# A change to a kernel

A Trainium2 kernel in raw Bass. Each change is traced through the code before it is run; then its result is given, and at the end why.

## The inputs

From the reference program:

~~~python
kernel_name = 'mk_gnn_ffn_d1_gnn_r8_7a2eb6'
~~~

The reference program's inputs, by name, type and shape:

~~~text
x: float32 [1250, 1024]
src: int32 [40000]
dst: int32 [40000]
L0_gnn_W_self0: float32 [1024, 1024]
L0_gnn_W_neigh0: float32 [1024, 1024]
L0_gnn_b0: float32 [1024]
L0_gnn_W_self1: float32 [1024, 1024]
L0_gnn_W_neigh1: float32 [1024, 1024]
L0_gnn_b1: float32 [1024]
L0_ffn_rw1: float32 [1024, 1024]
L0_ffn_rb1: float32 [1024]
L0_ffn_rw2: float32 [1024, 8]
L0_ffn_rb2: float32 [8]
L0_ffn_ew1: float32 [8, 1024, 256]
L0_ffn_eb1: float32 [8, 256]
L0_ffn_ew2: float32 [8, 256, 1024]
L0_ffn_eb2: float32 [8, 1024]
~~~

## The kernel

This version passes the check below. Parts that the changes do not touch are left out, as marked.

~~~python
from contextlib import ExitStack
import concourse.bass as bass
from concourse import mybir
F32 = mybir.dt.float32
F32R = mybir.dt.float32r
BF16 = mybir.dt.bfloat16
F16 = mybir.dt.float16
I32 = mybir.dt.int32
U16 = mybir.dt.uint16
ALU = mybir.AluOpType
ACT = mybir.ActivationFunctionType
AX = mybir.AxisListType
ds = bass.ds
N = 1250
D = 1024
P = 125
NT = N // P
KT = D // 128
E = 40000
NCH = E // P
G = 4
W = 25
NW = N // W
KW = NT * W
SPAN = 1024
# ... lines 26 to 31 stand in the diff
HID = 256
TOP = 2
M = 256
# ... lines 35 to 41 stand in the diff
    deepest = max(lag for lag, _ in stages)
    loops = (n - deepest - 1) // 2
    def plain(t):
        for lag, part in stages:
            if 0 <= t - lag < n:
# ... lines 47 to 49 left out
    with e.Fori(0, loops) as r:
# ... lines 51 to 58 left out
def build(nc, I, out):
    ctx = ExitStack()
    with ctx:
        prog = {k: [] for k in ("sync", "scalar", "vector", "gpsimd", "tensor")}
        def on(engine):
            return prog[engine].append
        def sem(name):
            return ctx.enter_context(nc.semaphore(name))
        top = nc.sbuf_base + (-nc.sbuf_base) % 32
        R_H, R_A, R_ACC, R_SLAB, R_WORK = (top + x for x in (0, 80000, 130016, 155040, 179616))
        R_CONST = R_WORK + 25344
        class Region:
            def __init__(self, at):
                self.at = at
# ... lines 73 to 79 left out
        C = Region(R_CONST)
        ident = C("ident", [128, 128], F32)
        ones = C("ones", [128, 128], F32)
        bias = C("bias", [128, 3, KT], F32)
        ones_r = C("ones_r", [P, 128], F32R)
        rw2 = C("rw2", [128, KT, NX], F32)
        mv = C("mv", [P, 2, 2], F32)
        stats = C("stats", [P, 2, 2, 6], F32)
        rstd = C("rstd", [P, 2, 4], F32)
        epst = C("epst", [128, 1], F32)
        logit = C("logit", [P, NT, NX], F32)
        flagi = C("flagi", [1, 8], I32)
        H = Region(R_H)
        h_hi = H("h_hi", [128, KT, N], F32R)
        h_lo = H("h_lo", [128, KT, N], F32R)
        adj = Region(R_A)("adj", [P, NT, N], F32R)
        adj_f = adj[:].bitcast(F32)
        S = Region(R_WORK)
        src_hot = S("src_hot", [P, 2, G, P], BF16)
        key_hot = S("key_hot", [P, 2, G, KW], BF16)
        seq_i = S("seq_i", [P, KW], I32)
        seq16 = S("seq16", [P, KW], F16)
        dcol = S("dcol", [P, NCH], F32)
        scol = S("scol", [P, NCH + G], F32)
        key = S("key", [P, NCH + G], F32)
# ... lines 105 to 107 left out
        junk = S("junk", [P, NCH], F32)
        src_now = S("src_now", [P, 2, G], F32)
        key_now = S("key_now", [P, 2, G], F32)
        counted = S("counted", [P, 2, KW], F32)
# ... lines 112 to 115 left out
        window = S("window", [P, FAST], F32)
        earlier = S("earlier", [NW, NW], F32)
        differ = S("differ", [NW, NW], F32)
        edge_i = S("edge_i", [NW, 1], I32)
        col = S("col", [P, 16], F32)
# ... lines 121 to 128 left out
        tabc = S("tabc", [1, FAST], I32)
        L = Region(R_ACC)
        xn = L("xn", [P, 2, D], F32)
        xin = L("xin", [P, 2, D], F32)
        L = Region(R_SLAB)
        w_raw = L("w_raw", [128, 2, KT, 128], F32)
        w_hi = L("w_hi", [128, 2, KT, 128], F32R)
        w_lo = L("w_lo", [128, 2, KT, 128], F32R)
        L = Region(R_WORK)
        yT = L("yT", [128, N], F32)
        self_part = L("self_part", [128, N], F32)
        dinv_row = L("dinv_row", [128, N], F32)
        y_hi = L("y_hi", [P, NT, 128], F32R)
        y_lo = L("y_lo", [P, NT, 128], F32R)
        L = Region(R_ACC)
# ... lines 144 to 150 stand in the diff
        rb2b = S("rb2b", [P, NX], F32)
        eb1c = S("eb1c", [128, NX * HK], F32)
        ids_i = S("ids_i", [128, NS * SUB], I32)
        id_now = S("id_now", [128, 2, SUB], I32)
        slot_now = S("slot_now", [P, 2, TOP], I32)
# ... lines 156 to 160 left out
        before = S("before", [P, P], F32)
# ... lines 162 to 174 left out
        first = S("first", [P, NX], F32)
# ... lines 176 to 194 left out
        gate_T = S("gate_T", [NX, N], F32)
        eb2 = S("eb2", [NX, D], F32)
        assert S.at <= R_WORK
        S = Region(R_WORK)
        o_rows = S("o_rows", [128, 2, SUB, D], F32)
        assert S.at <= R_CONST
        S = Region(R_H)
        pick = S("pick", [P, 2, TOP, D], F32)
        r_rows = S("r_rows", [P, 2, D], F32)
# ... lines 204 to 210 stand in the diff
        s_id = sem("s_id")
        s_rb2 = sem("s_rb2")
        s_ones = sem("s_ones")
        s_none = sem("s_none")
        s_small = [sem(f"s_small{i}") for i in range(6)]
        def wait_apart(e, sem, value):
            e.wait_ge(sem, value)
            e.sem_inc(s_none, 1)
        @on("gpsimd")
        def _(e):
            e.memset(ident[:], 0.0).then_inc(s_id, 1)
# ... lines 222 to 227 left out
        def _(e):
            e.dma_start(s_rows[:], I["src"].rearrange("(t p n) -> p t n", p=80, n=P)).then_inc(s_small[1], 16)
            for b, name in enumerate(("L0_gnn_b0", "L0_gnn_b1", "L0_ffn_rb1")):
                e.dma_start(bias[:, b, :], I[name].rearrange("(k p) -> p k", p=128),
                            allow_slow_non_contiguous=True).then_inc(s_small[3 + b], 16)
# ... lines 233 to 237 left out
        s_etp = sem("s_etp")
# ... lines 239 to 241 left out
        def _(e):
            e.dma_start(d_rows[:], I["dst"].rearrange("(t p n) -> p t n", p=80, n=P)).then_inc(s_small[0], 16)
            e.dma_start(d_seq[:], I["dst"].rearrange("(p n) -> p n", p=P)).then_inc(s_seq, 16)
            e.wait_ge(s_dn, 1)
            e.dma_start(d_next[0:P - 1, :], I["dst"][1:1 + (P - 1) * NCH].rearrange("(p n) -> p n", p=P - 1)).then_inc(s_next, 16)
            e.dma_start(d_next[P - 1:P, 0:NCH - 1], I["dst"][1 + (P - 1) * NCH:E].rearrange("(p n) -> p n", p=1)).then_inc(s_next, 16)
# ... lines 248 to 263 left out
        def _(e):
# ... lines 265 to 269 left out
            def link(ins):
                n[0] += 1
                ins.then_inc(s_tb, 1)
                e.wait_ge(s_tb, n[0])
# ... lines 274 to 305 left out
            e.sem_inc(s_ecast, 1)
            e.wait_ge(s_etp, 5)
            link(e.tensor_copy(dd, ps[0:NW, 4, 8:9]))
            link(e.tensor_scalar(past[:], step_n[0:NW, :], first_, None, ALU.is_ge))
            link(e.tensor_scalar(past_d[:], past[:], dd, None, ALU.mult))
            e.sem_inc(s_ecast, 1)
            e.wait_ge(s_next, 32)
            e.wait_ge(s_seq, 16)
            link(e.tensor_tensor(junk[:], d_seq[:], d_next[:], ALU.is_gt))
            link(e.tensor_reduce(col[:, 8:9], junk[:], AX.X, ALU.add))
            e.sem_inc(s_ecast, 1)
# ... lines 317 to 327 stand in the diff
        @on("tensor")
        def _(e):
            e.wait_ge(s_id, 2)
            e.wait_ge(s_ones, 1)
            def turn(i, rows):
                e.wait_ge(s_ecast, i + 1)
                for t in range(4):
                    mm = e.transpose(ps[0:P, i, 80 * t:80 * t + 80], rows[:, t, :], ident[0:80, 0:80])
                mm.then_inc(s_etp, 1)
            turn(0, d_rowf)
            e.wait_ge(s_tb, 1)
            for bank, row in ((2, 0), (3, P - 1)):
                mm = e.matmul(ps[0:NW, bank, 0:NCH], ident[0:P, row:row + 1].to_broadcast([P, NW]), dcol[:],
# ... lines 341 to 354 left out
        def split_slab(e, u, loaded, value, done):
            wait_apart(e, loaded, value)
            e.tensor_copy(w_hi[:, u, :, :], w_raw[:, u, :, :]).then_inc(done, 1)
        def rest_slab(e, u, done, value):
            e.wait_ge(done, value)
            e.tensor_tensor(w_lo[:, u, :, :], w_raw[:, u, :, :], w_hi[:, u, :, :].bitcast(F32), ALU.subtract).then_inc(done, 1)
        def product(e, bank, u, wait, full):
            for c, (a, w) in enumerate(COLS):
                wait(c)
                passes = ((w_hi, h_hi), (w_hi, h_lo), (w_lo, h_hi))
                n = 0
                for k in range(KT):
                    for wt, ht in passes:
                        n += 1
                        mm = e.matmul(ps[:, bank + c, 0:w], wt[:, u, k, :], ht[:, k, a:a + w],
# ... lines 370 to 376 stand in the diff
            w_ok = [sem(f"{tag}_wok{u}") for u in range(2)]
            @on("sync")
            def _(e):
                loadable(e)
                for u, w in enumerate((w_neigh, w_self)):
                    e.dma_start(w_raw[:, u, :, :], view(w)[:, :, 0:128]).then_inc(w_in[u], 16)
# ... lines 383 to 394 stand in the diff
            x_in = [sem(f"{tag}_in{u}") for u in range(2)]
            st = sem(f"{tag}_st")
            sq = sem(f"{tag}_sq")
            xr = sem(f"{tag}_xr")
            tp = sem(f"{tag}_tp")
            hi = sem(f"{tag}_hi")
            lo = sem(f"{tag}_lo")
            t_st = [sem(f"{tag}_ts{u}") for u in range(2)] if kept is not None else []
            sm = sem(f"{tag}_sm") if kept is not None else None
            @on("sync")
            def _(e):
                free(e)
                e.sem_inc(xr, 2)
                def load(i, u):
                    e.dma_start(rows(i, u), src[ds(i * P, P), :]).then_inc(x_in[u], 16)
                def store(i, u):
                    e.wait_ge(xr, i + 3)
                    e.dma_start(t_out[ds(i * P, P), :], xn[:, u, :]).then_inc(t_st[u], 16)
# ... lines 413 to 477 left out
            def _(e):
# ... lines 479 to 481 left out
                def head(i, u, q):
                    e.wait_ge(xr, i + 3)
                    for g in range(2):
# ... lines 485 to 488 left out
                        mm.then_inc(tp, 1)
                pipeline(e, NT, (0, head))
            if kept is not None:
                @on("gpsimd")
                def _(e):
                    def add(i, u, q):
                        e.wait_ge(xr, i + 3)
                        e.tensor_tensor(rows(i, u), rows(i, u), xn[:, u, :], ALU.add).then_inc(sm, 1)
                    pipeline(e, NT, (0, add))
            return dict(lo=(lo, 2 * NT + 4), t_st=t_st, sm=(sm, NT + 2))
        ln0 = layer_norm("ln0", I["x"], lambda e: None)
        s_az = sem("s_az")
        s_acc = sem("s_acc")
# ... lines 502 to 589 stand in the diff
        def sums(e, ones_, adj_):
            for c, (a, w) in enumerate(COLS):
                for k in range(NT):
                    mm = e.matmul(ps[:, 3 + c, 0:w], ones_, adj_[:, k, a:a + w], start=(k == 0), stop=(k == NT - 1))
                mm.then_inc(s_deg, 1)
# ... lines 595 to 600 stand in the diff
            with e.If(big):
                sums(e, ones[0:P, :], adj_f)
            with e.Else():
                e.sem_inc(s_deg, 3)
        @on("vector")
        def _(e):
            for c, (a, w) in enumerate(COLS):
                e.wait_ge(s_deg, c + 1)
                e.tensor_reduce(col[0:1, 10 + c:11 + c], ps[0:1, 3 + c, 0:w], AX.X, ALU.max).then_inc(s_big, 1)
            e.wait_ge(s_big, 3)
            e.tensor_reduce(col[0:1, 13:14], col[0:1, 10:13], AX.X, ALU.max).then_inc(s_big, 1)
            e.wait_ge(s_big, 4)
            e.tensor_scalar(col[0:1, 14:15], col[0:1, 13:14], EXACT, None, ALU.is_ge).then_inc(s_big, 1)
            e.wait_ge(s_big, 5)
# ... lines 615 to 624 stand in the diff
            agg_out = sem(f"{tag}_aggout")
            t_full = sem(f"{tag}_tfull")
            t_hi = sem(f"{tag}_thi")
            t_free = sem(f"{tag}_tfree")
            sp_free = sem(f"{tag}_spfree")
            u_done = sem(f"{tag}_udone")
# ... lines 631 to 637 stand in the diff
            def _(e):
                with e.Fori(1, KT) as m:
                    for u, w in enumerate((w_neigh, w_self)):
                        e.wait_ge(w_ok[u], 2 * m)
                        e.dma_start(w_raw[:, u, :, :], view(w)[:, :, ds(m * 128, 128)]).then_inc(w_in[u], 16)
            @on("gpsimd")
            def _(e):
                with e.Fori(1, KT) as m:
                    for u, full, n in ((0, x_full, 3 * m), (1, z_full, 6 * m - 3)):
                        e.wait_ge(full, n)
                        split_slab(e, u, w_in[u], 16 * m + 16, w_ok[u])
                        rest_slab(e, u, w_ok[u], 2 * m + 1)
# ... lines 650 to 656 stand in the diff
                def neigh(m):
                    e.wait_ge(w_ok[0], 2 * m + 2)
                    product(e, 0, 0, lambda c: e.wait_ge(x_free, 3 * m + c + 1), x_full)
                def own(m):
                    e.wait_ge(w_ok[1], 2 * m + 2)
                    product(e, 3, 1, lambda c: e.wait_ge(agg_out, 3 * m + c + 1), z_full)
                def turn(n0, source, partitions, width):
                    for g, (t, n) in enumerate(GROUPS):
                        e.wait_ge(t_free, n0 + g // 2)
                        for i in range(n):
# ... lines 667 to 717 stand in the diff
                        e.activation(yT[:, a:a + w], ps[:, c, 0:w], ACT.Copy).then_inc(x_free, 1)
                def own(m):
                    for c, (a, w) in enumerate(COLS):
                        e.wait_ge(z_full, 6 * m + c + 1)
                        wait_apart(e, sp_free, 3 * m + c + 1)
                        e.activation(self_part[:, a:a + w], ps[:, 3 + c, 0:w], ACT.Identity,
                                     bias=bias[:, b, ds(m, 1)]).then_inc(own_out, 1)
                def high(m):
                    for g, (t, n) in enumerate(GROUPS):
                        e.wait_ge(t_full, T * m + g + 1)
# ... lines 728 to 750 stand in the diff
                step(0, first=True)
# ... lines 752 to 759 stand in the diff
                def low(m):
                    for g, (t, n) in enumerate(GROUPS):
                        e.wait_ge(t_hi, 3 * m + g + 1)
# ... lines 763 to 770 stand in the diff
                        e.wait_ge(agg_out, 3 * m + c + 1 + 3)
                        e.tensor_tensor(layer_out[:, a:a + w], layer_out[:, a:a + w], self_part[:, a:a + w], ALU.add)\
                            .then_inc(u_done, 1)
                        e.wait_ge(u_done, 3 * m + c + 1)
                        e.sem_inc(sp_free, 1)
                def residual(m):
                    e.wait_ge(x_in, 16 * m + 16)
                    e.wait_ge(st, 16 * m + 16)
                    for g, (t, n) in enumerate(GROUPS):
                        e.wait_ge(t_full, T * m + 3 + g + 1)
                        e.tensor_tensor(x2_slab[:, t:t + n, :], ps[0:P, 6 + g % 2, 0:128 * n].rearrange("p (k n) -> p k n", k=n),
# ... lines 782 to 842 stand in the diff
        rw1_view = I["L0_ffn_rw1"].rearrange("(k p) n -> p k n", p=128)
        @on("sync")
        def _(e):
            e.dma_start(rw2[:], I["L0_ffn_rw2"].rearrange("(k p) n -> p k n", p=128)).then_inc(s_small[2], 16)
            for u in range(2):
                e.wait_ge(l1["w_ok"][u], 2 * KT)
                e.dma_start(w_raw[:, u, :, :], rw1_view[:, :, 128 * u:128 * u + 128]).then_inc(r_in[u], 16)
        @on("gpsimd")
        def _(e):
            e.wait_ge(l1["z_full"][0], 6 * (KT - 1) + 3)
            for u in range(2):
                split_slab(e, u, r_in[u], 16, r_ok)
                rest_slab(e, u, r_ok, 2 * u + 1)
# ... lines 856 to 862 left out
        def _(e):
            with e.Fori(1, KT // 2) as q:
                for u in range(2):
                    e.wait_ge(r_ok, 4 * q + 2 * u - 2)
                    e.dma_start(w_raw[:, u, :, :], rw1_view[:, :, ds(q * 256 + 128 * u, 128)]).then_inc(r_in[u], 16)
        @on("gpsimd")
        def _(e):
            with e.Fori(1, KT // 2) as q:
                for u in range(2):
                    e.wait_ge(r_full, 6 * q + 3 * u)
                    split_slab(e, u, r_in[u], 16 * q + 16, r_ok)
                    rest_slab(e, u, r_ok, 4 * q + 2 * u + 1)
# ... lines 875 to 908 left out
        def _(e):
            normed(e)
            e.memset(hidden[:, 0, :], 0.0).then_inc(r_zero, 1)
            e.wait_ge(r_log, KT + 2)
        b_st = sem("b_st")
        @on("sync")
        def _(e):
            e.wait_ge(*ln2["sm"])
            e.dma_start(r_d.rearrange("(t p) n -> p t n", p=P), x2_all[:]).then_inc(b_st, 16)
# ... lines 918 to 954 left out
            def link(ins):
                n[0] += 1
                ins.then_inc(g_v, 1)
                e.wait_ge(g_v, n[0])
# ... lines 959 to 1139 left out
        bank = lambda g: ps[:, g % 2, :].rearrange("p (k n) -> p k n", k=2)
# ... lines 1141 to 1152 left out
            def rows(s, u, q, groups=range(4)):
                for g in groups:
                    e.wait_ge(m_tx, 4 * s + g + 1 + 8)
                    e.activation(group(xt_hi, u, g), bank(g), ACT.Copy).then_inc(m_xhi, 1)
# ... lines 1157 to 1184 left out
            def rows(s, u, q, groups=range(4)):
                for g in groups:
                    e.wait_ge(m_xhi, 4 * s + g + 1)
                    e.tensor_tensor(group(xt_lo, u, g), bank(g), group(xt_hi, u, g).bitcast(F32), ALU.subtract).then_inc(m_xlo, 1)
# ... lines 1189 to 1275 left out
                def _(e, parts=parts):
                    for part in parts:
                        part(e)
# ... lines 1279 to 1295 left out
~~~

## The check

Each version is built for the chip and then run in the instruction-level simulator with its race detector on. The run must end, and the outputs must be finite and agree with the reference within bounds. A version can fail by a data race, a semaphore race, a deadlock, NaN or inf, wrong values, a read of memory that it has not written, or a refusal by the build. The simulator fills memory that was never written with NaN and refuses most reads of bytes that still belong to an earlier tile. The race detector takes semaphore waits and drains, with what follows from them, as order. Queue order serves between TensorE's matmuls and transposes, except in the row-tile case below; on another engine it does not order a compute instruction's write after an earlier compute instruction's read, whatever the distance. It also counts as data races, when nothing orders them, two engines on one PSUM bank and 32-partition quadrant, reads included; two matmuls from different row tiles of one tiling mode into one bank and quadrant; and two Pool instructions in which different Q7 cores both read or both write the same 16 partitions, the cores being counted from each operand's start partition. A wait on an engine's compute instruction covers its earlier compute instructions. Most reads of SBUF or PSUM bytes last written under another tensor's name are refused, padding included.

## Change 1, to the kernel above

~~~diff
--- before.py
+++ after.py
@@ -26,6 +26,8 @@
 EXACT = 4096.0
 FAST = NCH // G + NW
 ROUNDS = NCH // G
+SLOTS = 2 * KT
+LEAD = 2
 GROUPS = ((0, 4), (4, 4), (8, 2))
 COLS = ((0, 418), (418, 416), (834, 416))
 NX = 8
@@ -35,7 +37,6 @@
 NS = (TOP * N + NX * (M - 1)) // M
 SUB = M // 128
 HK = HID // 128
-H_IN = 4
 EPS = 1e-5
 ROUND = 1.5 * 2.0 ** 23
 def pipeline(e, n, *stages):
@@ -144,7 +145,11 @@
         layer_out = L("layer_out", [128, N], F32)
         x_slab = L("x_slab", [P, NT, 128], F32)
         x2_slab = L("x2_slab", [P, NT, 128], F32)
-        h_in = Region(R_ACC + 5024)("h_in", [128, H_IN, N], F32)
+        L = Region(R_ACC)
+        yT0 = L("yT0", [128, N], F32)
+        self0 = L("self0", [128, N], F32)
+        y_hi0 = L("y_hi0", [P, NT, 128], F32R)
+        y_lo0 = L("y_lo0", [P, NT, 128], F32R)
         x2_all = Region(R_A)("x2_all", [P, NT, D], F32)
         hidden = Region(R_ACC + 8192)("hidden", [128, 2, N], F32)
         S = Region(R_CONST + 3072)
@@ -204,7 +209,8 @@
         y_rows = S("y_rows", [P, 2, D], F32)
         ps = ctx.enter_context(nc.psum_tensor("ps", [128, 8, 512], F32))
         o_d = nc.dram_tensor("o_d", (NS * M, D), F32, kind="Internal").ap()
-        h1_d = nc.dram_tensor("h1_d", (KT, 128, N), F32, kind="Internal").ap()
+        y_d = nc.dram_tensor("y_d", (KT, 2, P, NT, 128), F32R, kind="Internal").ap()
+        self_d = nc.dram_tensor("self_d", (KT, 128, N), F32, kind="Internal").ap()
         x2_d = nc.dram_tensor("x2_d", (N, D), F32, kind="Internal").ap()
         t_d = nc.dram_tensor("t_d", (N, D), F32, kind="Internal").ap()
         r_d = nc.dram_tensor("r_d", (N, D), F32, kind="Internal").ap()
@@ -317,11 +323,13 @@
             e.wait_ge(s_etp, 6)
             link(e.tensor_scalar(window[:], ps[0:P, 5, 0:FAST], -float(SPAN), float(SPAN), ALU.mult, ALU.add))
             link(e.tensor_scalar(tabj[:], ps[0:1, 5, 0:FAST], 1.0, None, ALU.subtract))
+            e.wait_ge(s_etp, 7)
+            link(e.tensor_scalar(col[0:1, 14:15], ps[0:1, 4, 16:17], 0.0, None, ALU.is_gt))
+            link(e.tensor_copy(flagi[:, 0:1], col[0:1, 14:15]))
+            link(e.tensor_scalar(col[0:1, 13:14], col[0:1, 14:15], float(NCH), None, ALU.mult))
             link(e.scalar_tensor_tensor(out=junk[0:1, 0:FAST], in0=step_n[0:1, :], scalar=float(G),
                                         in1=ps[0:1, 5, 256:256 + FAST], op0=ALU.mult, op1=ALU.add))
-            link(e.tensor_scalar(tabc[:], junk[0:1, 0:FAST], float(NCH), None, ALU.min))
-            e.wait_ge(s_etp, 7)
-            link(e.tensor_scalar(flagi[:, 0:1], ps[0:1, 4, 16:17], 0.0, None, ALU.is_equal))
+            link(e.tensor_scalar(tabc[:], junk[0:1, 0:FAST], col[0:1, 13:14], float(NCH), ALU.max, ALU.min))
             link(e.memset(col[:, 9:10], 0.0))
             link(e.memset(col[:, 15:16], -float(SPAN)))
             e.tensor_copy(ones_r[:], ones[0:P, :]).then_inc(s_tab, 1)
@@ -370,7 +378,7 @@
                                       start=(n == 1), stop=(n == 3 * KT))
                 mm.then_inc(full, 1)
         view = lambda w: w.rearrange("(k p) n -> p k n", p=128)
-        def first_slabs(tag, w_self, w_neigh, loadable, splittable):
+        def first_slabs(tag, w_self, w_neigh, loadable, splittable, split=2):
             x_full = sem(f"{tag}_xfull")
             z_full = sem(f"{tag}_zfull")
             w_in = [sem(f"{tag}_win{u}") for u in range(2)]
@@ -383,12 +391,12 @@
             @on("gpsimd")
             def _(e):
                 splittable(e)
-                for u in range(2):
+                for u in range(split):
                     split_slab(e, u, w_in[u], 16, w_ok[u])
                     rest_slab(e, u, w_ok[u], 1)
             return w_self, w_neigh, x_full, z_full, w_in, w_ok
         nothing = lambda e: None
-        slabs0 = first_slabs("l0", I["L0_gnn_W_self0"], I["L0_gnn_W_neigh0"], nothing, nothing)
+        slabs0 = first_slabs("l0", I["L0_gnn_W_self0"], I["L0_gnn_W_neigh0"], nothing, nothing, 1)
         def layer_norm(tag, src, free, t_out=None, kept=None):
             rows = (lambda i, u: kept[:, ds(i, 1), :].rearrange("p a n -> p (a n)")) if kept is not None else \
                 (lambda i, u: xin[:, u, :])
@@ -502,88 +510,204 @@
         @on("gpsimd")
         def _(e):
             e.memset(adj_f, 0.0).then_inc(s_az, 1)
-        now = sem("now")
-        hot = sem("hot")
-        prod = sem("prod")
-        out_ = sem("out_")
-        took = sem("took")
-        moved = sem("moved")
         class Counts:
-            def scalar(e, n, u, c, base):
-                wait_apart(e, hot, n + 1)
+            def __init__(self, tag):
+                self.now = sem(f"{tag}_now")
+                self.hot = sem(f"{tag}_hot")
+                self.prod = sem(f"{tag}_prod")
+                self.out = sem(f"{tag}_out")
+                self.took = sem(f"{tag}_took")
+            def start(self, e):
+                e.sem_inc(self.hot, 2)
+                e.sem_inc(self.prod, 2)
+                e.sem_inc(self.out, 1)
+                e.sem_inc(self.took, 2)
+            def place(self, e, n, u, c, base):
+                wait_apart(e, self.hot, n + 1)
                 e.activation(src_now[:, u, :], scol[:, ds(c, G)], ACT.Copy)
-                e.activation(key_now[:, u, :], key[:, ds(c, G)], ACT.Identity, bias=base).then_inc(now, 1)
-            def evict(e, n, u):
-                e.wait_ge(took, n + 1)
-                wait_apart(e, prod, n + 3)
-                e.activation(counted[:, u, :], ps[0:P, u, 0:KW], ACT.Copy).then_inc(out_, 1)
-            def vector(e, n, u):
-                e.wait_ge(now, n + 1)
-                e.wait_ge(prod, n + 1)
+                e.activation(key_now[:, u, :], key[:, ds(c, G)], ACT.Identity, bias=base).then_inc(self.now, 1)
+            def evict(self, e, n, u):
+                e.wait_ge(self.took, n + 1)
+                wait_apart(e, self.prod, n + 3)
+                e.activation(counted[:, u, :], ps[0:P, 6, 0:KW], ACT.Copy).then_inc(self.out, 1)
+            def rows(self, e, n, u):
+                e.wait_ge(self.now, n + 1)
+                e.wait_ge(self.prod, n + 1)
                 for g in range(G):
                     e.tensor_scalar(src_hot[:, u, g, :], seq16[:, 0:P], src_now[:, u, g:g + 1], None, ALU.is_equal)
                 for g in range(G):
                     ins = e.tensor_scalar(key_hot[:, u, g, :], seq16[:], key_now[:, u, g:g + 1], None, ALU.is_equal)
-                ins.then_inc(hot, 1)
-            def tensor(e, n, u):
-                e.wait_ge(hot, n + 3)
-                e.wait_ge(out_, n + 1)
+                ins.then_inc(self.hot, 1)
+            def multiply(self, e, n, u):
+                e.wait_ge(self.hot, n + 3)
+                e.wait_ge(self.out, n + 1)
                 for g in range(G):
-                    mm = e.matmul(ps[0:P, u, 0:KW], src_hot[:, u, g, :], key_hot[:, u, g, :], start=(g == 0), stop=(g == G - 1))
-                mm.then_inc(prod, 1)
-            def gpsimd(e, n, u, j):
-                e.wait_ge(out_, n + 3)
-                wait_apart(e, took, n + 2)
+                    mm = e.matmul(ps[0:P, 6, 0:KW], src_hot[:, u, g, :], key_hot[:, u, g, :], start=(g == 0), stop=(g == G - 1))
+                mm.then_inc(self.prod, 1)
+            def add(self, e, n, u, j):
+                e.wait_ge(self.out, n + 2)
+                wait_apart(e, self.took, n + 2)
                 cols = adj_f[:, :, ds(j * W, W)]
-                e.tensor_tensor(cols, counted[:, u, :].rearrange("p (t w) -> p t w", t=NT), cols, ALU.add).then_inc(took, 1)
+                e.tensor_tensor(cols, counted[:, u, :].rearrange("p (t w) -> p t w", t=NT), cols, ALU.add).then_inc(self.took, 1)
         def window_of(e, s):
             return e.value_load(tabj[0:1, ds(s, 1)], min_val=0, max_val=NW - 1)
         def chunk_of(e, s):
             return e.value_load(tabc[0:1, ds(s, 1)], min_val=0, max_val=NCH)
-        def fast(engine, e):
-            pipeline(e, FAST, *dict(
-                scalar=((0, lambda s, u, q: Counts.scalar(e, s, u, chunk_of(e, s), window[:, ds(s, 1)])),
-                        (2, lambda s, u, q: Counts.evict(e, s, u))),
-                vector=((0, lambda s, u, q: Counts.vector(e, s, u)),),
-                tensor=((0, lambda s, u, q: Counts.tensor(e, s, u)),),
-                gpsimd=((0, lambda s, u, q: Counts.gpsimd(e, s, u, window_of(e, s))),))[engine])
-        def full(engine, e):
-            base = col[:, 9:10]
-            with e.Fori(0, NW) as j:
-                n = j * ROUNDS
-                pipeline(e, ROUNDS, *dict(
-                    scalar=((0, lambda s, u, q: Counts.scalar(e, n + s, u, s * G, base)),
-                            (2, lambda s, u, q: Counts.evict(e, n + s, u))),
-                    vector=((0, lambda s, u, q: Counts.vector(e, n + s, u)),),
-                    tensor=((0, lambda s, u, q: Counts.tensor(e, n + s, u)),),
-                    gpsimd=((0, lambda s, u, q: Counts.gpsimd(e, n + s, u, j)),))[engine])
-                if engine == "scalar":
-                    wait_apart(e, now, n + ROUNDS)
-                    e.activation(base, base, ACT.Identity, bias=col[:, 15:16]).then_inc(moved, 1)
-                    e.wait_ge(moved, j + 1)
-        def both(engine):
+        moved = sem("moved")
+        any_order, by_order = Counts("any"), Counts("sorted")
+        def unsorted(engine):
             @on(engine)
             def _(e):
                 e.wait_ge(s_tab, 1)
                 e.wait_ge(s_az, 1)
                 if engine == "tensor":
-                    e.sem_inc(hot, 2)
-                    e.sem_inc(prod, 2)
-                    e.sem_inc(out_, 2)
-                    e.sem_inc(took, 2)
+                    any_order.start(e)
+                    by_order.start(e)
+                base = col[:, 9:10]
                 flag = e.value_load(flagi[0:1, 0:1], min_val=0, max_val=1)
                 with e.If(flag):
-                    fast(engine, e)
+                    with e.Fori(0, NW) as j:
+                        n = j * ROUNDS
+                        pipeline(e, ROUNDS, *dict(
+                            scalar=((0, lambda s, u, q: any_order.place(e, n + s, u, s * G, base)),
+                                    (2, lambda s, u, q: any_order.evict(e, n + s, u))),
+                            vector=((0, lambda s, u, q: any_order.rows(e, n + s, u)),),
+                            tensor=((0, lambda s, u, q: any_order.multiply(e, n + s, u)),),
+                            gpsimd=((0, lambda s, u, q: any_order.add(e, n + s, u, j)),))[engine])
+                        if engine == "scalar":
+                            wait_apart(e, any_order.now, n + ROUNDS)
+                            e.activation(base, base, ACT.Identity, bias=col[:, 15:16]).then_inc(moved, 1)
+                            e.wait_ge(moved, j + 1)
                     if engine == "gpsimd":
-                        e.wait_ge(took, FAST + 2)
+                        e.wait_ge(any_order.took, NW * ROUNDS + 2)
                 with e.Else():
-                    full(engine, e)
-                    if engine == "gpsimd":
-                        e.wait_ge(took, NW * ROUNDS + 2)
-                if engine == "gpsimd":
-                    e.sem_inc(s_acc, 1)
+                    e.sem_inc(s_none, 1)
         for engine in ("scalar", "vector", "gpsimd", "tensor"):
-            both(engine)
+            unsorted(engine)
+        assert FAST == SLOTS * KT + LEAD
+        _, _, x_full, z_full, w_in, w_ok = slabs0
+        x_free = sem("x_free")
+        own_out = sem("own_out")
+        t_full = sem("t_full")
+        t_hi = sem("t_hi")
+        t_free = sem("t_free")
+        y_st = sem("y_st")
+        TURNS = {9: 0, 12: 1, 15: 2}
+        def high_group(e, g, out):
+            t, n = GROUPS[g]
+            return out[:, t:t + n, :], ps[0:P, 7, 0:128 * n].rearrange("p (k n) -> p k n", k=n)
+        def tiles(e, body):
+            with e.Fori(0, KT - 1) as m:
+                body(m, False)
+            body(KT - 1, True)
+        @on("tensor")
+        def _(e):
+            e.wait_ge(*ln0["lo"])
+            e.sem_inc(x_free, 3)
+            e.sem_inc(own_out, 3)
+            e.sem_inc(z_full, 3)
+            e.sem_inc(t_free, 1)
+            def body(m, last):
+                for t in range(SLOTS):
+                    own, k = divmod(t, KT)
+                    if k == 0:
+                        e.wait_ge(w_ok[own], 2 * m + 2)
+                    for p, (wt, ht) in enumerate(((w_hi, h_hi), (w_hi, h_lo), (w_lo, h_hi))):
+                        for c, (a, w) in enumerate(COLS):
+                            if k == 0 and p == 0:
+                                e.wait_ge((x_free, own_out)[own], 3 * m + c + 1)
+                            mm = e.matmul(ps[:, 3 * own + c, 0:w], wt[:, own, k, :], ht[:, k, a:a + w],
+                                          start=(k == 0 and p == 0), stop=(k == KT - 1 and p == 2))
+                            if k == KT - 1 and p == 2:
+                                mm.then_inc((x_full, z_full)[own], 1)
+                    if t in TURNS:
+                        g = TURNS[t]
+                        e.wait_ge(x_free, 3 * m + 6)
+                        e.wait_ge(t_free, 3 * m + g + 1)
+                        i0, n = GROUPS[g]
+                        for i in range(n):
+                            mm = e.transpose(ps[0:P, 7, 128 * i:128 * i + 128], yT0[:, P * (i0 + i):P * (i0 + i + 1)], ident[:])
+                        mm.then_inc(t_full, 1)
+                    by_order.multiply(e, SLOTS * m + t, t % 2)
+            tiles(e, body)
+            for n in range(SLOTS * KT, FAST):
+                by_order.multiply(e, n, n % 2)
+        @on("scalar")
+        def _(e):
+            e.wait_ge(s_small[3], 16)
+            e.wait_ge(*ln0["lo"])
+            def place(s, u):
+                by_order.place(e, s, u, chunk_of(e, s), window[:, ds(s, 1)])
+            for s in range(LEAD):
+                place(s, s % 2)
+            def body(m, last):
+                for t in range(SLOTS):
+                    place(SLOTS * m + t + LEAD, t % 2)
+                    by_order.evict(e, SLOTS * m + t, t % 2)
+                    if t == KT - 1:
+                        for c, (a, w) in enumerate(COLS):
+                            e.wait_ge(x_full, 3 * m + c + 1)
+                            e.activation(yT0[:, a:a + w], ps[:, c, 0:w], ACT.Copy).then_inc(x_free, 1)
+                    if t in TURNS:
+                        if TURNS[t] == 0:
+                            e.wait_ge(y_st, 48 * m + 16)
+                        e.wait_ge(t_full, 3 * m + TURNS[t] + 1)
+                        to, bank = high_group(e, TURNS[t], y_hi0)
+                        e.activation(to, bank, ACT.Copy).then_inc(t_hi, 1)
+                    if t == SLOTS - 1:
+                        for c, (a, w) in enumerate(COLS):
+                            wait_apart(e, z_full, 3 * m + c + 1 + 3)
+                            e.activation(self0[:, a:a + w], ps[:, 3 + c, 0:w], ACT.Identity,
+                                         bias=bias[:, 0, ds(m, 1)]).then_inc(own_out, 1)
+            tiles(e, body)
+            for n in range(SLOTS * KT, FAST):
+                by_order.evict(e, n, n % 2)
+        @on("vector")
+        def _(e):
+            for s in range(LEAD):
+                by_order.rows(e, s, s % 2)
+            def body(m, last):
+                for t in range(SLOTS):
+                    by_order.rows(e, SLOTS * m + t + LEAD, t % 2)
+                    if t in TURNS:
+                        e.wait_ge(t_hi, 3 * m + TURNS[t] + 1)
+                        to, bank = high_group(e, TURNS[t], y_lo0)
+                        e.tensor_tensor(to, bank, high_group(e, TURNS[t], y_hi0)[0].bitcast(F32),
+                                        ALU.subtract).then_inc(t_free, 1)
+            tiles(e, body)
+        @on("gpsimd")
+        def _(e):
+            def body(m, last):
+                for t in range(SLOTS):
+                    s = SLOTS * m + t
+                    by_order.add(e, s, t % 2, window_of(e, s))
+                    if t == 1:
+                        e.wait_ge(z_full, 3 * m + 3)
+                        split_slab(e, 1, w_in[1], 16 * m + 16, w_ok[1])
+                    if t == 4:
+                        rest_slab(e, 1, w_ok[1], 2 * m + 1)
+                    if t == KT + 1 and not last:
+                        e.wait_ge(x_full, 3 * m + 3)
+                        split_slab(e, 0, w_in[0], 16 * m + 32, w_ok[0])
+                    if t == KT + 4 and not last:
+                        rest_slab(e, 0, w_ok[0], 2 * m + 3)
+            tiles(e, body)
+            for n in range(SLOTS * KT, FAST):
+                by_order.add(e, n, n % 2, window_of(e, n))
+            e.wait_ge(by_order.took, FAST + 2)
+            e.sem_inc(s_acc, 1)
+        @on("sync")
+        def _(e):
+            e.sem_inc(y_st, 16)
+            with e.Fori(1, KT) as m:
+                for u, w in enumerate((I["L0_gnn_W_neigh0"], I["L0_gnn_W_self0"])):
+                    e.wait_ge(w_ok[u], 2 * m)
+                    e.dma_start(w_raw[:, u, :, :], view(w)[:, :, ds(m * 128, 128)]).then_inc(w_in[u], 16)
+                e.wait_ge(t_free, 3 * m + 1)
+                for i, t in enumerate((y_hi0, y_lo0)):
+                    e.dma_start(y_d[ds(m - 1, 1), i].rearrange("a p t n -> p (a t) n"), t[:]).then_inc(y_st, 16)
+                e.wait_ge(own_out, 3 * m + 3)
+                e.dma_start(self_d[ds(m - 1, 1)].rearrange("a p n -> p (a n)"), self0[:]).then_inc(y_st, 16)
         s_deg = sem("s_deg")
         s_big = sem("s_big")
         s_drow = sem("s_drow")
@@ -595,6 +719,7 @@
         @on("tensor")
         def _(e):
             e.wait_ge(s_acc, 1)
+            e.wait_ge(own_out, 3 * KT + 3)
             sums(e, ones_r[:], adj)
             e.wait_ge(s_big, 6)
             big = e.value_load(flagi[0:1, 1:2], min_val=0, max_val=1)
@@ -615,10 +740,85 @@
             e.tensor_copy(flagi[:, 1:2], col[0:1, 14:15]).then_inc(s_big, 1)
             e.wait_ge(s_deg, 6)
             for c, (a, w) in enumerate(COLS):
-                e.tensor_scalar(self_part[:, a:a + w], ps[:, 3 + c, 0:w], 1.0, None, ALU.max).then_inc(s_drow, 1)
+                e.tensor_scalar(yT[:, a:a + w], ps[:, 3 + c, 0:w], 1.0, None, ALU.max).then_inc(s_drow, 1)
                 e.wait_ge(s_drow, 2 * c + 1)
-                e.reciprocal(dinv_row[:, a:a + w], self_part[:, a:a + w]).then_inc(s_drow, 1)
-        def layer(tag, slabs, b, last, free, h_ready, own_ready, meanwhile=None):
+                e.reciprocal(dinv_row[:, a:a + w], yT[:, a:a + w]).then_inc(s_drow, 1)
+        z2_full = sem("z2_full")
+        part_done = sem("part_done")
+        u_done = sem("u_done")
+        h_h = sem("h_h")
+        h_l = sem("h_l")
+        y_in = [sem(f"y_in{u}") for u in range(2)]
+        held = ((y_hi0, y_lo0, self0), (y_hi, y_lo, self_part))
+        h_row = lambda t, k: t[:, ds(k, 1), :].rearrange("p a n -> p (a n)")
+        def aggregate(e, banks, parts, big, ready, full):
+            def sums(parts, adj_):
+                for c, (a, w) in enumerate(COLS):
+                    ready(c)
+                    n = 0
+                    for k in range(NT):
+                        for y in parts:
+                            n += 1
+                            mm = e.matmul(ps[:, banks + c, 0:w], y[:, k, :], adj_[:, k, a:a + w],
+                                          start=(n == 1), stop=(n == 2 * NT))
+                    mm.then_inc(full, 1)
+            with e.If(big):
+                sums([y[:].bitcast(F32) for y in parts], adj_f)
+            with e.Else():
+                sums(parts, adj)
+        @on("sync")
+        def _(e):
+            e.wait_ge(s_acc, 1)
+            e.wait_ge(y_st, 48 * (KT - 1) + 16)
+            e.sem_inc(u_done, 3)
+            def load(i, u, q):
+                e.wait_ge(u_done, 3 * i + 3)
+                for t, d in zip(held[1 - u], (y_d[ds(i, 1), 0], y_d[ds(i, 1), 1], self_d[ds(i, 1)])):
+                    flat = "a p t n -> p (a t) n" if t is not held[1 - u][2] else "a p n -> p (a n)"
+                    e.dma_start(t[:], d.rearrange(flat)).then_inc(y_in[1 - u], 16)
+            pipeline(e, KT - 1, (0, load))
+        @on("tensor")
+        def _(e):
+            big = e.value_load(flagi[0:1, 1:2], min_val=0, max_val=1)
+            e.wait_ge(t_free, 3 * KT + 1)
+            aggregate(e, 0, held[0][:2], big, lambda c: None, z2_full)
+            e.wait_ge(s_drow, 6)
+            def item(i, u, q):
+                e.wait_ge(y_in[1 - u], 48 * q + 48)
+                aggregate(e, 3 - 3 * u, held[1 - u][:2], big, lambda c: e.wait_ge(u_done, 3 * i + c + 1), z2_full)
+            pipeline(e, KT - 1, (0, item))
+        @on("vector")
+        def _(e):
+            def total(n, k, banks, self_):
+                for c, (a, w) in enumerate(COLS):
+                    e.wait_ge(z2_full, 3 * n + c + 1)
+                    e.tensor_tensor(layer_out[:, a:a + w], ps[:, banks + c, 0:w], dinv_row[:, a:a + w], ALU.mult).then_inc(part_done, 1)
+                    e.wait_ge(part_done, 3 * n + c + 1)
+                    e.tensor_tensor(layer_out[:, a:a + w], layer_out[:, a:a + w], self_[:, a:a + w], ALU.add)\
+                        .then_inc(u_done, 1)
+                e.wait_ge(h_h, n + 1)
+                e.scalar_tensor_tensor(out=h_row(h_lo, k), in0=layer_out[:], scalar=0.0, in1=h_row(h_hi, k).bitcast(F32),
+                                       op0=ALU.max, op1=ALU.subtract).then_inc(h_l, 1)
+            total(0, KT - 1, 0, self0)
+            def item(i, u, q):
+                e.wait_ge(y_in[1 - u], 48 * q + 48)
+                total(i + 1, i, 3 - 3 * u, held[1 - u][2])
+            pipeline(e, KT - 1, (0, item))
+        @on("scalar")
+        def _(e):
+            def relu(n, k):
+                wait_apart(e, u_done, 3 * n + 6)
+                e.activation(h_row(h_hi, k), layer_out[:], ACT.Relu).then_inc(h_h, 1)
+            relu(0, KT - 1)
+            pipeline(e, KT - 1, (0, lambda i, u, q: relu(i + 1, i)))
+        def l0_products(e):
+            e.wait_ge(x_full, 3 * KT)
+            e.wait_ge(z_full, 3 * KT + 3)
+        def l0_split(e):
+            for u in range(2):
+                e.wait_ge(w_ok[u], 2 * KT)
+        slabs1 = first_slabs("l1", I["L0_gnn_W_self1"], I["L0_gnn_W_neigh1"], l0_split, l0_products)
+        def layer(tag, slabs, b, free):
             w_self, w_neigh, x_full, z_full, w_in, w_ok = slabs
             x_free = sem(f"{tag}_xfree")
             own_out = sem(f"{tag}_ownout")
@@ -631,7 +831,7 @@
             x_in = sem(f"{tag}_xin")
             st = sem(f"{tag}_st")
             x2_ok = sem(f"{tag}_x2ok")
-            T = 6 if last else 3
+            T = 6
             nat = lambda a: a.rearrange("(t p) n -> p t n", p=P)
             x_view, x2_view = nat(I["x"]), nat(x2_d)
             @on("sync")
@@ -650,7 +850,6 @@
             @on("tensor")
             def _(e):
                 free(e)
-                h_ready(e)
                 big = e.value_load(flagi[0:1, 1:2], min_val=0, max_val=1)
                 e.sem_inc(x_free, 3)
                 e.sem_inc(agg_out, 3)
@@ -667,51 +866,33 @@
                             mm = e.transpose(ps[0:P, 6 + g % 2, 128 * i:128 * i + 128],
                                              source[:, P * (t + i):P * (t + i + 1)], ident[:])
                         mm.then_inc(t_full, 1)
-                def sums(m, parts, adj_):
-                    for c, (a, w) in enumerate(COLS):
-                        e.wait_ge(own_out, 3 * m + c + 1)
-                        n = 0
-                        for k in range(NT):
-                            for y in parts:
-                                n += 1
-                                mm = e.matmul(ps[:, 3 + c, 0:w], y[:, k, :], adj_[:, k, a:a + w],
-                                              start=(n == 1), stop=(n == 2 * NT))
-                        mm.then_inc(z_full, 1)
-                def aggregate(m):
+                def aggregated(m):
                     e.wait_ge(t_free, T * m + 3)
-                    with e.If(big):
-                        sums(m, (y_hi[:].bitcast(F32), y_lo[:].bitcast(F32)), adj_f)
-                    with e.Else():
-                        sums(m, (y_hi, y_lo), adj)
+                    aggregate(e, 3, (y_hi, y_lo), big, lambda c: e.wait_ge(own_out, 3 * m + c + 1), z_full)
                 def back(m):
                     e.wait_ge(u_done, 3 * m + 3)
                     turn(T * m + 3, layer_out, 128, P)
                 def step(m, first=False, final=False):
-                    if first:
-                        own_ready(e)
                     own(m)
-                    if last and not first:
+                    if not first:
                         back(m - 1)
                     e.wait_ge(x_free, 3 * m + 6)
                     turn(T * m, yT, 128, P)
                     if not final:
                         neigh(m + 1)
-                    aggregate(m)
+                    aggregated(m)
                 neigh(0)
                 step(0, first=True)
                 with e.Fori(1, KT - 1) as m:
                     step(m)
                 step(KT - 1, final=True)
-                if last:
-                    back(KT - 1)
+                back(KT - 1)
             @on("scalar")
             def _(e):
                 e.wait_ge(s_small[3 + b], 16)
                 free(e)
-                own_ready(e)
                 e.sem_inc(sp_free, 3)
-                if last:
-                    e.sem_inc(st, 16)
+                e.sem_inc(st, 16)
                 def neigh(m):
                     for c, (a, w) in enumerate(COLS):
                         e.wait_ge(x_full, 3 * m + c + 1)
@@ -728,23 +909,16 @@
                         e.activation(y_hi[:, t:t + n, :], ps[0:P, 6 + g % 2, 0:128 * n].rearrange("p (k n) -> p k n", k=n),
                                      ACT.Copy).then_inc(t_hi, 1)
                 def store(m):
-                    if not last:
-                        e.wait_ge(u_done, 3 * m + 3)
-                        e.dma_start(h1_d[ds(m, 1), :, :].rearrange("a p n -> p (a n)"), layer_out[:]).then_inc(st, 16)
-                    else:
-                        e.wait_ge(x2_ok, 3 * m + 3)
-                        e.dma_start(x2_view[:, :, ds(m * 128, 128)], x2_slab[:]).then_inc(st, 16)
+                    e.wait_ge(x2_ok, 3 * m + 3)
+                    e.dma_start(x2_view[:, :, ds(m * 128, 128)], x2_slab[:]).then_inc(st, 16)
                 def fetch(m):
-                    if last:
-                        e.dma_start(x_slab[:], x_view[:, :, ds(m * 128, 128)]).then_inc(x_in, 16)
+                    e.dma_start(x_slab[:], x_view[:, :, ds(m * 128, 128)]).then_inc(x_in, 16)
                 def step(m, first=False, final=False):
                     own(m)
-                    if not last and not first:
-                        store(m - 1)
                     high(m)
                     if not final:
                         neigh(m + 1)
-                    if last and not first:
+                    if not first:
                         store(m - 1)
                     fetch(m)
                 neigh(0)
@@ -752,8 +926,7 @@
                 with e.Fori(1, KT - 1) as m:
                     step(m)
                 step(KT - 1, final=True)
-                if last:
-                    store(KT - 1)
+                store(KT - 1)
             @on("vector")
             def _(e):
                 free(e)
@@ -763,8 +936,6 @@
                         e.tensor_tensor(y_lo[:, t:t + n, :], ps[0:P, 6 + g % 2, 0:128 * n].rearrange("p (k n) -> p k n", k=n),
                                         y_hi[:, t:t + n, :].bitcast(F32), ALU.subtract).then_inc(t_free, 1)
                 def total(m):
-                    if not last:
-                        e.wait_ge(st, 16 * m)
                     for c, (a, w) in enumerate(COLS):
                         e.wait_ge(z_full, 6 * m + 3 + c + 1)
                         e.tensor_tensor(layer_out[:, a:a + w], ps[:, 3 + c, 0:w], dinv_row[:, a:a + w], ALU.mult).then_inc(agg_out, 1)
@@ -782,61 +953,19 @@
                                         x_slab[:, t:t + n, :], ALU.add).then_inc(x2_ok, 1)
                         e.wait_ge(x2_ok, 3 * m + g + 1)
                         e.sem_inc(t_free, 1)
-                def step(m, first=False, final=False):
-                    if last and not first:
+                def step(m, first=False):
+                    if not first:
                         residual(m - 1)
                     low(m)
-                    if final and meanwhile:
-                        meanwhile(e)
                     total(m)
                 step(0, first=True)
-                with e.Fori(1, KT - 1) as m:
+                with e.Fori(1, KT) as m:
                     step(m)
-                step(KT - 1, final=True)
-                if last:
-                    residual(KT - 1)
+                residual(KT - 1)
             return dict(st=st, z_full=(z_full, 6 * KT), w_ok=w_ok, u_done=u_done)
-        def turned(e):
-            e.wait_ge(ln0["lo"][0], ln0["lo"][1])
-            e.wait_ge(s_acc, 1)
-        h_got = [sem(f"h_got{u}") for u in range(H_IN)]
-        h_h = sem("h_h")
-        h_l = sem("h_l")
-        h_row = lambda t, k: t[:, ds(k, 1), :].rearrange("p a n -> p (a n)")
-        def relu_low(e, k, source):
-            e.wait_ge(h_h, k + 1)
-            e.scalar_tensor_tensor(out=h_row(h_lo, k), in0=source, scalar=0.0, in1=h_row(h_hi, k).bitcast(F32),
-                                   op0=ALU.max, op1=ALU.subtract).then_inc(h_l, 1)
-        l0 = layer("l0", slabs0, 0, False, turned, nothing, lambda e: e.wait_ge(s_drow, 6),
-                   lambda e: [relu_low(e, k, h_in[:, k % H_IN, :]) for k in range(KT - 1)])
-        def l0_products(e):
-            e.wait_ge(l0["z_full"][0], 6 * (KT - 1) + 3)
-        def l0_split(e):
-            for u in range(2):
-                e.wait_ge(l0["w_ok"][u], 2 * KT)
-        slabs1 = first_slabs("l1", I["L0_gnn_W_self1"], I["L0_gnn_W_neigh1"], l0_split, l0_products)
-        @on("sync")
-        def _(e):
-            for k in range(KT - 1):
-                e.wait_ge(l0["st"], 16 * k + 16)
-                if k >= H_IN:
-                    e.wait_ge(h_l, k - H_IN + 1)
-                e.dma_start(h_in[:, k % H_IN, :], h1_d[k]).then_inc(h_got[k % H_IN], 16)
-        @on("scalar")
-        def _(e):
-            l0_products(e)
-            for k in range(KT - 1):
-                e.wait_ge(h_got[k % H_IN], 16 * (k // H_IN) + 16)
-                e.activation(h_row(h_hi, k), h_in[:, k % H_IN, :], ACT.Relu).then_inc(h_h, 1)
-            e.wait_ge(l0["u_done"], 3 * KT)
-            e.activation(h_row(h_hi, KT - 1), layer_out[:], ACT.Relu).then_inc(h_h, 1)
-        @on("vector")
-        def _(e):
-            relu_low(e, KT - 1, layer_out[:])
         def relued(e):
             e.wait_ge(h_l, KT)
-        l1 = layer("l1", slabs1, 1, True, lambda e: (e.wait_ge(*l0["z_full"]), e.wait_ge(l0["st"], 16 * (KT - 1))),
-                   relued, nothing)
+        l1 = layer("l1", slabs1, 1, relued)
         r_in = [sem(f"r_in{u}") for u in range(2)]
         r_ok = sem("r_ok")
         r_full = sem("r_full")
~~~

### Trace

1. The hunks in order:
- Constants: SLOTS=16, LEAD=2 added, H_IN removed.
- SBUF: h_in replaced by yT0, self0, y_hi0, y_lo0 at R_ACC.
- DRAM: h1_d replaced by y_d and self_d.
- Tables: flagi sense inverted, tabc clamped through col[0:1,13:14], col 14 reused.
- first_slabs gets `split`.
- Counts becomes a class with two semaphore sets and PSUM bank 6 only. The unsorted path moves from Else to If, and the sorted path is interleaved with layer 0 products (banks 0-5) and transposes (bank 7).
- sums waits own_out. The degree scratch moves from self_part to yT.
- New aggregate phase over held buffers with y_in, z2_full, u_done, h_h, h_l.
- layer() is reduced to the last layer.

2. Sizes. FAST = 80+50 = 130 = 16*8+2, so the assert holds. At R_ACC, at 32-byte rounding: yT0 0-5000, self0 5024-10024, y_hi0 10048-15168, y_lo0 15168-20288, under the 25024 up to R_SLAB. These lie over xn and xin (0-16384). Scalar, tensor and, through t_hi, vector reach them only after `e.wait_ge(*ln0["lo"])`, which follows the last transposes of xn.

3. Does one PSUM bank for counts deadlock or collide? multiply n waits out >= n+1; with start 1 that is evict n-1. evict n waits prod >= n+3; with start 2, multiply n is done. counted[u] is rewritten once took >= n+1, meaning add n-2 is done. add waits out >= n+2, meaning evict n is done. place(t+2) waits hot >= t+3, which is rows t. rows(t+2) waits prod >= t+3, which is multiply t. No cycle appears at n=0, 1, 64 or 129; the last place is 112+15+2=129.

4. Interleave, m=0. Tensor finishes neigh at t=7; scalar writes yT0 at t=7 (x_free 6); turn 0 at t=9 waits x_free 6 and t_free 1. Scalar at t=9 waits y_st 16, given by sync's own increment. gpsimd t=1 splits slab 1 with z_full 3 (initial) and w_in 16; tensor t=8 needs w_ok[1] 2, from gpsimd t=4. Slab 0 for m=1 waits x_full 3 and w_in[0] 32, loaded at sync m=1 after w_ok[0] 2. For m=6, gpsimd needs w_in[0] 128 from sync m=7, whose predecessor needs t_free 19 and own_out 21, both from body 5. It progresses.

5. Reuse of the staged buffers. At body m scalar waits y_st 48m+16 before y_hi0, so the three DMAs of tile m-1 have landed before y_hi0, y_lo0 (after t_hi) and self0 (t=15) are rewritten. yT0 is rewritten after t_full of all three groups. The last tile stays in held[0], matching `total(0, KT - 1, 0, self0)`.

6. Aggregate phase counters. Load i waits u_done 3i+3. Sync gives 3 and total n gives 3, so load 1 (held[0]) starts after total(0). Item i on tensor waits 3i+c+1, which is column c of total(i-1). y_in[1] reaches 48 after load 0, and item 0 waits that. relu n waits 3n+6; vector waits h_h n+1 before overwriting layer_out. Banks 3-5 are free after `e.wait_ge(s_drow, 6)`. These counts close.

7. Is the first load into held[1] safe? Its code is
`e.wait_ge(s_acc, 1)`, `e.wait_ge(y_st, 48 * (KT - 1) + 16)`, `e.sem_inc(u_done, 3)`, then `e.wait_ge(u_done, 3 * i + 3)` with i=0, met at once. Targets are y_hi, y_lo and self_part in R_WORK. At 32-byte rounding yT is 0, self_part 5024, dinv_row 10048, y_hi 15072-20192, y_lo 20192-25312.

8. What still lives there after s_acc? The degree check on vector runs after it: tensor waits s_acc, does sums, and only then vector executes `e.tensor_reduce(col[0:1, 10 + c:11 + c], ...)`, the reduce into col 13, `tensor_scalar(col[0:1, 14:15], ...)` and `tensor_copy(flagi[:, 1:2], col[0:1, 14:15])`. So col must live until s_big 6.

9. Where is col? S starts at R_WORK: src_hot 2000, key_hot 4000, seq_i 1000, seq16 500, dcol 1280, scol 1296, key 1296 end near 11456. junk ends 12736, src_now and key_now 12800, counted 14816, window 15360, earlier 15584, differ 15808, edge_i 15840. Even with nothing in the left-out declarations col starts about 15840, inside y_hi. Anything added pushes it further into y_hi or y_lo, which run to 25312 of the region's 25344. The omitted lines 105-107 and 112-115 could rebase S, which the page does not show; no printed line does.

10. Is there an order the other way? The removed l0 layer wrote y_hi by scalar only after t_full. Tensor reached that after `e.wait_ge(s_big, 6)` on its own queue, so the old write followed col's last read. The new sync block has no s_big, s_deg or s_drow wait. The DMA of y_hi on partitions 0-124 and the vector accesses to col[0:1, 10:15] are therefore unordered. The DMA can land during the 30 sums matmuls, after which vector writes col values into a loaded y_hi or y_lo element, so a wrong product is possible too.

11. Is self_part (5024-10024) also disturbed? key_hot, seq16, dcol and scol have their last readers before took 132 and hence s_acc. The degree scratch moved to yT, clear of it. yT covers src_hot and part of key_hot, whose tensor reads precede s_deg. dinv_row covers key, read by scalar before `now` of place 129. These close.

12. Remaining: l1 weights wait x_full 24 and z_full 27 (start 3 plus 24). x_slab over self0 and y_hi0 is fetched after h_l 8. The tabc operands are legal: a [1,1] fp32 pointer scalar and an immediate. The inverted flag matches the inverted If.

13. Weighing. The counters of the interleave close. The fault met first is the load of held[1] behind s_acc, while col, laid over y_hi or y_lo, is still being written and read by vector. It depends on no schedule for the detector, only on col staying in the R_WORK region. The forecast is a data race.

Verdict before the run: it fails with a data race (chance of passing: 22 in 100).

### Result

The version was refused by the build.

~~~text
ValueError: only gpsimd can initiate dmas that cast (dtypes that differ, or float32r to float32r), but attempted to cast in_=AP(tensor=SBTensorHandle(name='y_hi0_107', shape=VecI64([125, 10, 128]), dtype=dt.float32r, base_partition=0, manual_sbuf_range=(156576, 161696), manual_base_name='y_hi0', donated_from=None), offset=0, ap=[[1280, 125], [128, 10], [1, 128]], const_val=None, runtime_checks=(), dep_tracking_offset=None) to out=AP(tensor=DRamTensorHandle(name='y_d', shape=VecI64([8, 2, 125, 10, 128]), dtype=dt.float32r, base_partition=0, manual_sbuf_range=None, manual_base_name=None, donated_from=None), offset=RuntimeValue(val=BinaryOp(left=RuntimeValue(val=BinaryOp(left=RuntimeValue(val=RegisterHandles(handles=(RegisterHandle(name="SP_SP___fori_201_i_snap_204", engine=SP),)), min_val=1, max_val=7, guaranteed_mod_val=0, out_of_modulus=1), right=RuntimeValue(val=-1, min_val=-1, max_val=
  line 1422, in kernel: build(nc, aps, out)
  line 1404, in build: @engine
  line 1407, in _: part(e)
  line 708, in _: e.dma_start(y_d[ds(m - 1, 1), i].rearrange("a p t n -> p (a t) n"), t[:]).then_inc(y_st, 16)
~~~

## Trying a fix

The message refuses a DMA on SP at line 708: `y_hi0` is float32r [125, 10, 128], `y_d` float32r [8, 2, 125, 10, 128]. Float32r to float32r counts as a cast, which only gpsimd may issue; the message is cut inside the offset. The diff set it off by declaring `y_d` as `F32R` and moving `t[:]` unviewed. The load into `held[1 - u]` repeats the slip. A repair needs plain float32 on both sides, leaving the bytes as they are.

Two hidden orders are mended too: step 10's overlap of the load and `col`; and `total` rewriting `layer_out` after the `h_lo` instruction's read without waiting. Raising `u_done` on vector, behind `s_deg` 6, cures the first.

~~~diff
--- before.py
+++ after.py
@@ -210,5 +210,5 @@
         ps = ctx.enter_context(nc.psum_tensor("ps", [128, 8, 512], F32))
         o_d = nc.dram_tensor("o_d", (NS * M, D), F32, kind="Internal").ap()
-        y_d = nc.dram_tensor("y_d", (KT, 2, P, NT, 128), F32R, kind="Internal").ap()
+        y_d = nc.dram_tensor("y_d", (KT, 2, P, NT, 128), F32, kind="Internal").ap()
         self_d = nc.dram_tensor("self_d", (KT, 128, N), F32, kind="Internal").ap()
         x2_d = nc.dram_tensor("x2_d", (N, D), F32, kind="Internal").ap()
@@ -706,5 +706,5 @@
                 e.wait_ge(t_free, 3 * m + 1)
                 for i, t in enumerate((y_hi0, y_lo0)):
-                    e.dma_start(y_d[ds(m - 1, 1), i].rearrange("a p t n -> p (a t) n"), t[:]).then_inc(y_st, 16)
+                    e.dma_start(y_d[ds(m - 1, 1), i].rearrange("a p t n -> p (a t) n"), t[:].bitcast(F32)).then_inc(y_st, 16)
                 e.wait_ge(own_out, 3 * m + 3)
                 e.dma_start(self_d[ds(m - 1, 1)].rearrange("a p n -> p (a n)"), self0[:]).then_inc(y_st, 16)
@@ -771,10 +771,10 @@
             e.wait_ge(s_acc, 1)
             e.wait_ge(y_st, 48 * (KT - 1) + 16)
-            e.sem_inc(u_done, 3)
             def load(i, u, q):
                 e.wait_ge(u_done, 3 * i + 3)
                 for t, d in zip(held[1 - u], (y_d[ds(i, 1), 0], y_d[ds(i, 1), 1], self_d[ds(i, 1)])):
                     flat = "a p t n -> p (a t) n" if t is not held[1 - u][2] else "a p n -> p (a n)"
-                    e.dma_start(t[:], d.rearrange(flat)).then_inc(y_in[1 - u], 16)
+                    to = t[:].bitcast(F32) if t is not held[1 - u][2] else t[:]
+                    e.dma_start(to, d.rearrange(flat)).then_inc(y_in[1 - u], 16)
             pipeline(e, KT - 1, (0, load))
         @on("tensor")
@@ -800,4 +800,6 @@
                 e.scalar_tensor_tensor(out=h_row(h_lo, k), in0=layer_out[:], scalar=0.0, in1=h_row(h_hi, k).bitcast(F32),
                                        op0=ALU.max, op1=ALU.subtract).then_inc(h_l, 1)
+                e.wait_ge(h_l, n + 1)
+            e.sem_inc(u_done, 3)
             total(0, KT - 1, 0, self0)
             def item(i, u, q):
~~~

Float32 views make both directions plain copies. Load 0 now waits for vector's own increment, which follows `s_deg` 6 and so tensor's wait for `s_big` 6; the last use of `col` is done by then. Every `u_done` increment comes from one queue, and the `h_l` wait orders the rewrite of `layer_out`; the counts stay. The other engines' programs may not have been built yet, so register use in the sixteen-slot bodies, or another uncovered order, is the remaining risk. Chance of passing: 62 in 100.

The patched version passed the check.

The run confirms the float32 views; the patched version was not run on a chip. The refusal is cured. The try's "needs plain float32 on both sides" is too strict: GpSimd may issue a DMA that casts. The other orders came in the same patch, so none is proven alone, and `col` lying under `held[1]` is a guess at left-out lines, though the try states it as fact. Load 0 loses its overlap with the degree check; scratch outside `R_WORK` would keep it where `col` is the reason.

## Why change 1 failed

The Trainium skill, on its page "DMA: Bandwidth & Descriptors", gives the rule: a float32r source is read as float32, so a float32r destination always casts, and a casting DMA belongs to GpSimd's queue. Before the change layer 0 sent only float32 tiles through DRAM: `layer_out` to `h1_d` and back to `h_in`. Its float32r tiles stayed in SBUF. With float32 at both ends the same 4-byte words move as a plain copy.

On a chip. The build refuses this version, so no program exists and nothing reaches a chip.

The trace in hindsight. The forecast was wrong: step 13 called the load into `held[1]` "the fault met first", but the build refused the store of `y_hi0` before anything ran. Step 1 listed `y_d` without its dtype. Step 5 took "the three DMAs of tile m-1" as legal and counted only semaphores. Step 7 did the same for the loads. Step 12 checked operand legality for `tabc` but not for the new DMAs. Reading the dtypes beside the issuer `@on("sync")` would have shown the refusal.

Step 6 closed too early. After `.then_inc(h_l, 1)` the next `total` writes `layer_out` on vector with no wait for that read, and under the check's rules queue order does not order a write after an earlier read there (race not run).

The race of steps 7 to 10, between loads into `held[1]` and the degree check in `col`, is likely but not run: the build stopped first, and the exact place of `col` is not printed. The patched version orders the first load after that check, because `u_done` is now started on vector behind `s_deg` 6.

To carry over. When a change adds a DMA, compare the dtype of both ends with its issuing engine before counting semaphores. Dtypes that differ, or float32r at both ends, make the DMA a cast, which only GpSimd may issue.
